# A change to a kernel

A Trainium2 kernel in raw Bass. Each change is traced through the code before it is run; then its result is given, and at the end why.

## The inputs

From the reference program:

~~~python
kernel_name = 'mk_conv_seq_d1_conv_nchw512_7d1596'
_drawn_inputs = setup_inputs
def setup_inputs(seed: int = 0):
    np.random.seed(seed)
    _w = jnp.asarray
    def _rec_inputs():
        import jax
        import jax.numpy as jnp
        _gk = jax.random.key(seed)
        x = 7.22e-05 + 1 * jax.random.normal(jax.random.fold_in(_gk, 1), (16, 512, 32, 32), jnp.float32)
        return x
    x = _rec_inputs()
    def _L0_conv_setup():
        import jax, jax.numpy as jnp
        import numpy as np
        B, C, H, W = (16, 512, 32, 32)
        GROUPS = 32
        EPS = 1e-05
        def _group_norm(x, w, b):
            Bs, Cs, Hs, Ws = x.shape
            xg = x.reshape(Bs, GROUPS, Cs // GROUPS, Hs, Ws)
            mean = xg.mean(axis=(2, 3, 4), keepdims=True)
            var = xg.var(axis=(2, 3, 4), keepdims=True)
            xn = (xg - mean) * jax.lax.rsqrt(var + EPS)
            xn = xn.reshape(Bs, Cs, Hs, Ws)
            return xn * w[None, :, None, None] + b[None, :, None, None]
        key = jax.random.key(seed)
        ks = jax.random.split(key, 7)
        s = 1.0 / np.sqrt(C)
        return {'x': jax.random.normal(ks[0], (B, C, H, W), dtype=jnp.float32), 'gn_w': jnp.ones((C,), dtype=jnp.float32), 'gn_b': jnp.zeros((C,), dtype=jnp.float32), 'qkv_w': jax.random.normal(ks[1], (3 * C, C), dtype=jnp.float32) * s, 'qkv_b': jnp.zeros((3 * C,), dtype=jnp.float32), 'proj_w': jax.random.normal(ks[2], (C, C), dtype=jnp.float32) * s, 'proj_b': jnp.zeros((C,), dtype=jnp.float32)}
    _L0_conv_all = _L0_conv_setup()
    _L0_conv_in = {k: v for k, v in _L0_conv_all.items() if k in ('gn_w', 'gn_b', 'qkv_w', 'qkv_b', 'proj_w', 'proj_b', )}
    del _L0_conv_all
    return {
        "x": x,
        "L0_conv_gn_w": _L0_conv_in["gn_w"],
        "L0_conv_gn_b": _L0_conv_in["gn_b"],
        "L0_conv_qkv_w": _L0_conv_in["qkv_w"],
        "L0_conv_qkv_b": _L0_conv_in["qkv_b"],
        "L0_conv_proj_w": _L0_conv_in["proj_w"],
        "L0_conv_proj_b": _L0_conv_in["proj_b"],
    }
def setup_inputs(seed=0):
    import zlib
    import numpy as np
    out = dict(_drawn_inputs(seed))
    spreads = {'L0_conv_gn_w': (1.0, 0.6),
     'L0_conv_gn_b': (0.0, 0.1),
     'L0_conv_qkv_b': (0.0, 0.1),
     'L0_conv_proj_b': (0.0, 0.1)}
    factors = {}
    for name, (base, spread) in spreads.items():
        noise = np.random.default_rng([zlib.crc32(name.encode()), seed]).standard_normal(out[name].shape)
        drawn = base * np.exp(spread * noise) if base else spread * noise
        out[name] = jnp.asarray(drawn.astype(out[name].dtype))
    for name, factor in factors.items():
        out[name] = (out[name] * factor).astype(out[name].dtype)
    return out
~~~

## The kernel

This version passes the check below. Parts that the changes do not touch are left out, as marked.

~~~python
from contextlib import ExitStack
import concourse.bass as bass
from concourse import mybir
P = 128
GROUPS = 32
EPS = 1e-5
ALU = mybir.AluOpType
ACT = mybir.ActivationFunctionType
F32 = mybir.dt.float32
F32R = mybir.dt.float32r
I32 = mybir.dt.int32
AX_X = mybir.AxisListType.X
RMAX = bass.bass_isa.ReduceOp.max
RADD = bass.bass_isa.ReduceOp.add
P1, P2, P3, P4, P5, P6, P7 = range(7)
def at(b, per_batch, k):
    return b * per_batch + k
def wait(eng, sem, value):
    if isinstance(value, int) and value <= 0:
        return
    eng.wait_ge(sem, value)
def group_norm_attention(nc, x, gn_w, gn_b, qkv_w, qkv_b, projT, proj_b, out):
    B, C, H, W = x.shape
    N = H * W
    CT = C // P
    NT = N // P
    CH = 512
    HC = C // 2
    GS = C // GROUPS
    SCALE = float(C) ** -0.5
    BANKS = 8
    assert C == CH and N == 2 * CH and CT == 4
# ... lines 33 to 36 left out
    G_ORDER = [(0, P1), (0, P5), (0, P6), (0, P2), (1, P1), (1, P5), (0, P4), (1, P6), (0, P3), (1, P2),
# ... lines 38 to 40 left out
    GH_ORDER = [(0, P1), (0, P7), (0, P6), (0, P2), (1, P1), (0, P4), (0, P3), (1, P7),
# ... lines 42 to 45 left out
    S_ORDER = [(0, P1), (0, P7), (0, P2), (1, P1), (0, P6), (1, P2), (1, P7), (1, P6), (0, P5), (1, P5),
# ... lines 47 to 49 left out
    H_ORDERS = [P1, P5, P6, P2, P4, P3, P7], [P1, P5, P2, P6, P4, P7, P3]
# ... lines 51 to 58 left out
    V_ORDER = [(0, P1), (1, P1), (0, P7), (0, P6), (1, P7), (1, P6), (0, P2), (1, P2), (0, P5), (1, P5),
# ... lines 60 to 75 left out
    with ExitStack() as ctx:
        def sb(name, shape, dt=F32):
            return ctx.enter_context(nc.sbuf_tensor(name, shape, dt))
        def sem(name):
            return ctx.enter_context(nc.semaphore(name))
        ps = ctx.enter_context(nc.psum_tensor("ps", [P, BANKS, CH], F32))
        with ExitStack() as early:
            wm_hi = early.enter_context(nc.sbuf_tensor("wm_hi", [P, 7, 2, HC], F32R))
            wm_lo = early.enter_context(nc.sbuf_tensor("wm_lo", [P, 7, 2, HC], F32R))
# ... lines 85 to 89 left out
        h_hi, h_lo = sb("h_hi", [P, 7, 2, CH], F32R), sb("h_lo", [P, 7, 2, CH], F32R)
# ... lines 91 to 94 left out
        with ExitStack() as early:
            g_hi = early.enter_context(nc.sbuf_tensor("g_hi", [P, 7, 2, CH], F32R))
            g_lo = early.enter_context(nc.sbuf_tensor("g_lo", [P, 7, 2, CH], F32R))
        v_hi, v_lo = sb("v_hi", [P, NT, C], F32R), sb("v_lo", [P, NT, C], F32R)
        pt_hi = sb("pt_hi", [P, NT, CH], F32R)
        xs_a = sb("xs_a", [P, 2, N])
        with ExitStack() as early:
            st = early.enter_context(nc.sbuf_tensor("st", [P, NT, 2, CH], F32))
        pt_lo = sb("pt_lo", [P, NT, 2, CH], F32R)
        xs_b = sb("xs_b", [P, 2, N])
        ob = sb("ob", [P, CT, CH])
        res = sb("res", [P, CT, CH])
        acc, tot = sb("acc", [P, 2, CH]), sb("tot", [P, 2, CH])
# ... lines 108 to 113 left out
        parts, cols = sb("parts", [P, 3 * CT, 2], F32R), sb("cols", [P, 2, 2, CT])
# ... lines 115 to 117 left out
        bn4 = bn[:, :, :, :].rearrange("p j a (s v) -> p j (a s) v", v=3)
        dmean, dsq, dvar = (sb(n, [P, CT, SUBS]) for n in ("dmean", "dsq", "dvar"))
        rstd, newt, c15 = (sb(n, [P, CT]) for n in ("rstd", "newt", "c15"))
        ha, hm, hb = (sb(n, [P, CT]) for n in ("ha", "hm", "hb"))
        few = sb("few", [P, 2, CH // P])
        sums_way = [nc.dram_tensor(f"sums_way{ch}", [CH], F32, kind="Internal").ap() for ch in range(2)]
        wm_keep = [nc.dram_tensor(f"wm_keep{k}", [P, 7 * C], F32, kind="Internal").ap() for k in range(2)]
        pv_keep = [nc.dram_tensor(f"pv_keep{k}", [P, 7 * C], F32, kind="Internal").ap() for k in range(2)]
# ... lines 126 to 132 stand in the diff
        pv_raw, pv_sum, pv_hid, pv_lod = sem("pv_raw"), sem("pv_sum"), sem("pv_hid"), sem("pv_lod")
        wm_kept, pv_kept, wm_in, pv_in = sem("wm_kept"), sem("pv_kept"), sem("wm_in"), sem("pv_in")
        vec_mm, vec_ev, vec_out = sem("vec_mm"), sem("vec_ev"), sem("vec_out")
        vec_in = [sem(f"vec_in{k}") for k in range(2)]
        bqkv_hid, bqkv_lod = sem("bqkv_hid"), sem("bqkv_lod")
        stat, first_coef, coef = sem("stat"), sem("first_coef"), sem("coef")
        h_full, h_sum, h_hid, h_lod = sem("h_full"), sem("h_sum"), sem("h_hid"), sem("h_lod")
        g_mm, g_seed, g_u4, g_sum = sem("g_mm"), sem("g_seed"), sem("g_u4"), sem("g_sum")
        g_p5, g_b11 = sem("g_p5"), sem("g_b11")
        g_hid, g_lod = sem("g_hid"), sem("g_lod")
        s_mm, s_seed, s_ev, s_add = sem("s_mm"), sem("s_seed"), sem("s_ev"), sem("s_add")
        s_out7 = sem("s_out7")
        maxed, max_all, shifted, exped = sem("maxed"), sem("max_all"), sem("shifted"), sem("exped")
        p_hid, p_lod, summed, sum_all, inverse = (sem(n) for n in ("p_hid", "p_lod", "summed", "sum_all", "inverse"))
        spread, few_inv, few_out = sem("spread"), sem("few_inv"), sem("few_out")
        v_mm, v_hid, v_lod = sem("v_mm"), sem("v_hid"), sem("v_lod")
        v_seed, v_out7, v_add = sem("v_seed"), sem("v_out7"), sem("v_add")
        o_mm, o_ev = sem("o_mm"), sem("o_ev")
        res0_in, res1_in, fin = sem("res0_in"), sem("res1_in"), sem("fin")
        scaled, done = sem("scaled"), sem("done")
        stored = [sem(f"stored{k}") for k in range(2)]
        last_in, last_off, last_seed, last_sum = (sem(n) for n in ("last_in", "last_off", "last_seed", "last_sum"))
        pool_at = sem("pool_at")
        def xs_tile(j):
            return (xs_a, xs_b)[j // 2][:, j % 2, :]
        def ob_tile(ch, j):
            if ch == 0:
                return ob[:, j, :]
            return xs_b[:, j // 2, (j % 2) * CH:(j % 2 + 1) * CH]
        A11, A12 = xs_a[:, :, 0:CH], xs_b[:, :, 0:CH]
        A21, A22 = xs_a[:, :, CH:N], xs_b[:, :, CH:N]
        hsum = res[:, 0:2, :]
        H_FROM = {P1: A11, P2: A12, P4: A22, P5: hsum, P6: hsum, P7: A21, P3: A22}
        G_SUMS = {(0, P6): st[:, 2, 0, :], (0, P4): st[:, 3, 0, :], (0, P5): st[:, 6, 0, :],
                  (1, P6): st[:, 7, 0, :], (1, P4): st[:, 2, 1, :], (1, P5): st[:, 3, 1, :]}
        G_P5 = [G_SUMS[0, P4], G_SUMS[1, P4]]
        G_B11 = [st[:, 6, 1, :], st[:, 7, 1, :]]
        def g_bank(s, what):
            return 4 * s + "aury".index(what)
        def g_from(s, p):
            if p in (P4, P5, P6):
                return G_SUMS[s, p]
            return ps[:, g_bank(s, {P1: "a", P2: "u", P3: "y", P7: "r"}[p]), :]
        def g_offset(s, p):
            if p in (P4, P5):
                return None
            return {P1: gbias[:, s:s + 1], P7: tbias[:, s:s + 1]}.get(p, gbias[:, 2 + s:3 + s])
        def s_bank(i, what):
            return 4 * i + "auye".index(what)
        def v_part(part, s):
            if part == "low":
                return res[:, s, :], (4 + s, slice(0, C))
            if part == "c11":
                return ps[:, s_bank(s % 2, "a"), 0:HC], (s, slice(0, HC))
            return ps[:, s_bank(s % 2, "u"), 0:HC], (s, slice(HC, C))
        def one_batch(view, b, js, ns):
            if isinstance(b, int):
                return view[b, :, js, ns]
            return view[bass.ds(b, 1), :, js, ns].rearrange("b p j n -> (b p) j n")
        def channel_stats(dve, b, part):
            j, half = divmod(part, 2)
            first = isinstance(b, int) and b == 0
            if first and part == 0:
                dve.wait_ge(x0a_in, 16)
            if first and part == CT:
                dve.wait_ge(x0b_in, 16)
            if not first and part == 0:
                dve.wait_ge(xa_copy_in, at(b, 16, 0))
            if not first and part == CT:
                dve.wait_ge(xb_in, at(b, 16, 0))
            src = xs_tile(j)[:, half * CH:(half + 1) * CH] if first or j >= 2 else ob[:, part, :]
# ... lines 204 to 215 left out
        def group_means(dve, b):
            k = 2 * CT
            if isinstance(b, int) and b == 0:
                dve.wait_ge(consts, 2)
# ... lines 220 to 224 left out
            nc.vector.tensor_tensor(dmean[:, :, :], bn4[:, :, :, 1],
                                    gmean.unsqueeze(2).broadcast_to([P, CT, SUBS]),
                                    ALU.subtract).then_inc(stat, 1)
# ... lines 228 to 239 left out
        def first_coefs(dve):
# ... lines 241 to 243 left out
            for _ in range(NEWTON):
# ... lines 245 to 249 left out
                nc.vector.scalar_tensor_tensor(out=rstd[:, :], in0=newt[:, :], scalar=1.5, in1=rstd[:, :],
                                               op0=ALU.subtract, op1=ALU.mult).then_inc(first_coef, 1)
# ... lines 252 to 258 left out
            nc.vector.tensor_tensor(hb[:, :], gnb[:, :], hm[:, :], ALU.subtract).then_inc(first_coef, 1)
        def norm_coefs(pool, b):
            pool.wait_ge(stat, at(b, STATS, STATS))
            k = -COEFS
            for _ in range(NEWTON):
# ... lines 264 to 267 left out
                nc.gpsimd.tensor_tensor(newt[:, :], c15[:, :], newt[:, :], ALU.subtract).then_inc(coef, 1)
# ... lines 269 to 276 left out
            nc.gpsimd.tensor_tensor(hb[:, :], gnb[:, :], hm[:, :], ALU.subtract).then_inc(coef, 1)
# ... lines 278 to 286 left out
        def h_hi_half(act, b, p):
            act.wait_ge(h_full, at(b, CT, 2 if p == P1 else CT))
            if p in (P5, P7, P6, P3):
                act.wait_ge(h_sum, hsum_at(b, p))
            nc.scalar.activation(h_hi[:, p, :, :], H_FROM[p], ACT.Copy).then_inc(h_hid, 1)
        def h_lo_half(dve, b, p):
            dve.wait_ge(h_hid, h_at(b, p))
            nc.vector.tensor_tensor(h_lo[:, p, :, :], H_FROM[p], h_hi[:, p, :, :].bitcast(F32),
                                    ALU.subtract).then_inc(h_lod, 1)
# ... lines 296 to 300 left out
        def h_s3(dve, b):
            dve.wait_ge(h_sum, hsum_at(b, P5))
            nc.vector.tensor_tensor(A21, A11, A21, ALU.subtract).then_inc(h_sum, 1)
        def h_s2(dve, b):
            dve.wait_ge(h_lod, h_at(b, P5))
            nc.vector.tensor_tensor(hsum, hsum, A11, ALU.subtract).then_inc(h_sum, 1)
        def h_s4(dve, b):
            dve.wait_ge(h_sum, hsum_at(b, P6))
# ... lines 309 to 321 stand in the diff
            nc.vector.tensor_tensor(obias[:, :], obias[:, :], bp[:, :], ALU.add).then_inc(vec_out, 1)
            dve.wait_ge(vec_out, 4)
        def h_rest(dve, b):
            h_lo_half(dve, b, P5)
            h_s2(dve, b)
            h_lo_half(dve, b, P2)
            h_lo_half(dve, b, P6)
            h_lo_half(dve, b, P4)
            h_s4(dve, b)
            h_lo_half(dve, b, P7)
            h_lo_half(dve, b, P3)
        def product(bank, lhs, rhs, first, last, seeded=False, cs=slice(0, CH)):
            (lh, ll), (rh, rl) = lhs, rhs
            nc.tensor.matmul(ps[:, bank, cs], lh, rh, start=first, stop=False, skip_group_check=seeded)
            nc.tensor.matmul(ps[:, bank, cs], lh, rl, start=False, stop=False, skip_group_check=seeded)
            return nc.tensor.matmul(ps[:, bank, cs], ll, rh, start=False, stop=last, skip_group_check=seeded)
# ... lines 338 to 344 stand in the diff
        PV_ORDER = [P1, P2, P3, P5, P7, P6, P4]
        pk_raw = [res[:, 2:4, :], ob[:, 2:4, :]]
        PB11, PB12 = pk_raw[0][:, :, 0:HC], pk_raw[0][:, :, HC:C]
        PB21, PB22 = pk_raw[1][:, :, 0:HC], pk_raw[1][:, :, HC:C]
        pk = {P1: PB11, P2: PB21, P3: PB22, P6: PB12, P5: quarter(xs_b[:, 1, 0:CH]),
                 P7: quarter(xs_b[:, 1, CH:N]), P4: quarter(tot[:, 1, :])}
        PV_FROM = [ps[:, 4:6, :], ps[:, 6:8, :]]
        wsum = [ob[:, k, :].rearrange("p (t c) -> p t c", t=2) for k in range(CT)]
        W11, W12 = ps[:, 0:2, 0:HC], ps[:, 0:2, HC:C]
        W21, W22 = ps[:, 2:4, 0:HC], ps[:, 2:4, HC:C]
        WT1, WT3, WT2, WT4 = wsum
        W12_OUT = WT4
        WM_FROM = [(P1, W11), (P2, W21), (P3, W22), (P5, WT1), (P6, WT2), (P7, WT3), (P4, WT4)]
# ... lines 358 to 363 left out
        def weight_product(pe):
            hi, lo = WS_HI[0], WS_LO[0]
            for t in range(CT):
                pe.wait_ge(ws_lod, 2 * t + 2)
                for j in range(CT):
                    js = slice(j * P, (j + 1) * P)
                    mm = product(j, (hi[:, 0, t, js], lo[:, 0, t, js]), (hi[:, 1, t, :], lo[:, 1, t, :]),
# ... lines 371 to 396 stand in the diff
                                 start=t == 0, stop=False)
                mm = nc.tensor.matmul(ps[0:2, bank, :], parts[:, first + t, :], WS_LO[pair][:, 1, t, :],
                                      start=False, stop=t == CT - 1)
            mm.then_inc(vec_mm, 1)
        def weight_hi(act, pair, t):
            for i, k in enumerate(PAIRS[pair]):
                act.wait_ge(w_in[k][t], 16)
                nc.scalar.activation(WS_HI[pair][:, i, t, :], RAW[pair][:, i, t, :], ACT.Copy).then_inc(ws_hid, 1)
        def weight_lo(eng, lod, pair, t, which=(0, 1)):
            for i in which:
                eng.wait_ge(ws_hid, (pair * CT + t) * 2 + i + 1)
                eng.tensor_tensor(WS_LO[pair][:, i, t, :], RAW[pair][:, i, t, :],
                                  WS_HI[pair][:, i, t, :].bitcast(F32), ALU.subtract).then_inc(lod, 1)
# ... lines 410 to 416 stand in the diff
            sp.dma_start(xs_b[:, :, :], xv[0, :, 2:4, :]).then_inc(x0b_in, 16)
            load_weights(sp, 1)
            offset_columns(sp, 0)
            sp.wait_ge(wm_lod, 7)
            for k, w in enumerate((wm_hi, wm_lo)):
                sp.dma_start(wm_keep[k], w[:, :, :, :].rearrange("p k t c -> p (k t c)").bitcast(F32)).then_inc(wm_kept, 16)
            offset_columns(sp, 1)
            sp.wait_ge(wm_kept, 32)
        def pool_setup(pool):
            for vec, src in ((gnw, gn_w), (gnb, gn_b), (bqkv, qkv_b), (bp, proj_b)):
                pool.dma_start(vec[:, :], src).then_inc(small_in, 16)
            nc.gpsimd.memset(c15[:, :], 1.5).then_inc(consts, 1)
            nc.gpsimd.memset(chan[:, :], 0.0).then_inc(consts, 1)
            nc.gpsimd.memset(ones[:, :], 1.0).then_inc(consts, 1)
            pool.wait_ge(small_in, 4 * 16)
            pool.wait_ge(bqkv_hid, 1)
            nc.gpsimd.tensor_tensor(parts[:, :, 1], bqkv[:, :], parts[:, :, 0].bitcast(F32),
                                    ALU.subtract).then_inc(bqkv_lod, 1)
            for t in range(POOL_TILES):
                if t == 1:
                    pool.wait_ge(first_coef, FIRST_COEFS)
                weight_lo(pool, ws_lod_pool, 1, t)
            pool.wait_ge(consts, 3)
# ... lines 440 to 454 stand in the diff
                wait(act, wm_sum, k - 2)
                nc.scalar.activation(wm_hi[:, p, :, :], src, ACT.Copy).then_inc(wm_hid, 1)
        def wm_lower(dve, ks):
            for k in ks:
                p, src = WM_FROM[k]
                dve.wait_ge(wm_hid, k + 1)
                nc.vector.tensor_tensor(wm_lo[:, p, :, :], src, wm_hi[:, p, :, :].bitcast(F32),
                                        ALU.subtract).then_inc(wm_lod, 1)
        def act_setup(act):
            for t in range(CT):
                weight_hi(act, 0, t)
            act.wait_ge(small_in, 4 * 16)
            nc.scalar.activation(parts[:, :, 0], bqkv[:, :], ACT.Copy).then_inc(bqkv_hid, 1)
            weight_hi(act, 1, 0)
# ... lines 469 to 476 stand in the diff
            normalize(act, 0, 1)
            h_hi_half(act, 0, P1)
            normalize(act, 0, 2)
# ... lines 480 to 485 stand in the diff
                channel_stats(dve, 0, part)
            group_means(dve, 0)
# ... lines 488 to 505 stand in the diff
            wm_lower(dve, range(4, 6))
            h_lo_half(dve, 0, P6)
            h_lo_half(dve, 0, P2)
            wm_lower(dve, range(6, 7))
            scores_offset(dve)
        def pe_batch(pe, b, nxt):
            first = isinstance(b, int) and b == 0
            def g_product(s, p):
                if s == 0:
                    pe.wait_ge(h_lod, h_at(b, p))
                if (s, p) == G_ORDER[0]:
                    if not first:
                        pe.wait_ge(wm_in, at(b, 32, 0))
                if p == P1 and not first:
# ... lines 520 to 527 stand in the diff
                    pe.wait_ge(o_ev, at(b, 2 * CT, O_EV[4 * s + 2] - 2 * CT))
                if p in (P6, P2):
                    pe.wait_ge(g_seed, at(b, 4, 2 * s + 1))
                if p == P4:
                    pe.wait_ge(g_u4, at(b, 2, s + 1))
                if p in (P3, P7):
                    pe.wait_ge(g_seed, at(b, 4, 2 * s + 2))
                what = {P1: "a", P2: "a", P6: "u", P3: "u", P5: "r", P4: "r", P7: "y"}[p]
                js = slice(s * P, (s + 1) * P)
                for t in range(2):
                    mm = product(g_bank(s, what), (wm_hi[:, p, t, js], wm_lo[:, p, t, js]),
                                 (h_hi[:, p, t, :], h_lo[:, p, t, :]), p in (P1, P5) and t == 0,
                                 t == 1, seeded=True)
                mm.then_inc(g_mm, 1)
            def s_product(r, i, p):
# ... lines 543 to 545 left out
                if p == P1:
# ... lines 547 to 562 left out
                what = {P1: "a", P2: "a", P6: "u", P5: "u", P3: "u", P4: "y", P7: "e"}[p]
                ms = slice(s * P, (s + 1) * P)
                for t in range(2):
                    mm = product(s_bank(i, what), (h_hi[:, p, t, ms], h_lo[:, p, t, ms]),
                                 (g_hi[:, p, t, :], g_lo[:, p, t, :]), p in (P1, P7) and t == 0,
                                 t == 1, seeded=True)
                mm.then_inc(s_mm, 1)
            def v_product(r, i, p):
                s = 2 * r + i
                if (r, i, p) == (0, 0, P1):
                    if first:
# ... lines 574 to 576 left out
                if p == P1:
# ... lines 578 to 592 left out
                what = {P1: "a", P2: "a", P6: "u", P5: "u", P3: "u", P4: "y", P7: "e"}[p]
                ms = slice(s * P, (s + 1) * P)
                for t in range(2):
                    mm = product(s_bank(i, what), (h_hi[:, p, t, ms], h_lo[:, p, t, ms]),
                                 (pv_hi[:, p, t, :], pv_lo[:, p, t, :]), p in (P1, P7) and t == 0,
                                 t == 1, seeded=True, cs=slice(0, HC))
                mm.then_inc(v_mm, 1)
# ... lines 600 to 609 left out
            def outputs(ch):
                for m in range(NT):
# ... lines 612 to 614 left out
                    for j in (0, 3, 2, 1):
                        js = slice(j * P, (j + 1) * P)
                        if m == 0:
                            bank_left(ch, j)
                        mm = product(4 * ch + j, (v_hi[:, m, js], v_lo[:, m, js]),
                                     (pt_hi[:, m, :], pt_lo[:, m, ch, :]), m == 0, m == NT - 1)
                    mm.then_inc(o_mm, 1)
            def outputs_by_tile():
                def some(bank, j, ms, seeded=False):
                    js = slice(j * P, (j + 1) * P)
                    for m in ms:
                        if j == 0:
                            pe.wait_ge(p_lod, at(b, 2 * Q, Q + m // 2 + 1))
                        mm = product(bank, (v_hi[:, m, js], v_lo[:, m, js]), (pt_hi[:, m, :], pt_lo[:, m, 1, :]),
                                     m == 0 and not seeded, m == NT - 1, seeded=seeded)
                    return mm
                for q in range(NT // 4):
                    for j in range(CT - 1):
                        if q == 0:
                            bank_left(1, j)
                        some(CT + j, j, range(2 * q, 2 * q + 2))
                for j in range(CT - 1):
                    some(CT + j, j, range(NT // 2, NT)).then_inc(o_mm, 1)
                pe.wait_ge(last_seed, 1)
                some(0, CT - 1, range(NT), seeded=True).then_inc(o_mm, 1)
# ... lines 640 to 649 stand in the diff
                    s_product(r, i, p)
            for r in range(2):
                for i, p in V_ORDER:
                    v_product(r, i, p)
            outputs(0)
            if nxt is not None:
                outputs(1)
            else:
                outputs_by_tile()
        def act_batch(act, b, nxt, before):
            def pv_hi_half(p):
                nc.scalar.activation(pv_hi[:, p, :, :], pk[p], ACT.Copy).then_inc(pv_hid, 1)
            def g_seed_u(s):
                act.wait_ge(g_mm, at(b, GN, G_AT[s, P1]))
                if before is not None:
                    act.wait_ge(o_ev, at(b, 2 * CT, O_EV[4 * s + 1] - 2 * CT))
                nc.scalar.activation(ps[:, g_bank(s, "u"), :], ps[:, g_bank(s, "a"), :],
                                     ACT.Copy).then_inc(g_seed, 1)
            def g_seed_y(s):
                act.wait_ge(g_u4, at(b, 2, s + 1))
                if before is not None:
                    act.wait_ge(o_ev, at(b, 2 * CT, O_EV[4 * s + 3] - 2 * CT))
                nc.scalar.activation(ps[:, g_bank(s, "y"), :], ps[:, g_bank(s, "u"), :],
                                     ACT.Copy).then_inc(g_seed, 1)
            def g_p5_out(s):
                act.wait_ge(g_mm, at(b, GN, G_AT[s, P5]))
                nc.scalar.activation(G_P5[s], ps[:, g_bank(s, "r"), :], ACT.Copy).then_inc(g_p5, 1)
            def g_b11_out(s):
                act.wait_ge(g_mm, at(b, GN, G_AT[s, P2]))
                nc.scalar.activation(G_B11[s], ps[:, g_bank(s, "a"), :], ACT.Copy).then_inc(g_b11, 1)
            def g_hi_half(s, p):
                if p in (P4, P5, P6):
                    act.wait_ge(g_sum, at(b, 6, GSUM_AT[s, p]))
                else:
                    act.wait_ge(g_mm, at(b, GN, G_AT[s, {P1: P2, P2: P3, P3: P7, P7: P4}[p]]))
                off = g_offset(s, p)
                if off is None:
                    nc.scalar.activation(g_hi[:, p, s, :], g_from(s, p), ACT.Copy).then_inc(g_hid, 1)
                else:
                    nc.scalar.activation(g_hi[:, p, s, :], g_from(s, p), ACT.Identity, bias=off).then_inc(g_hid, 1)
            def s_seed_u(r, i):
                act.wait_ge(s_mm, at(b, SN, S_AT[r, i, P1]))
                if r == 0:
                    act.wait_ge(g_lod, at(b, 14, GH_AT[i, P4]))
                else:
                    act.wait_ge(s_ev, at(b, 8, 2 + i + 1))
                nc.scalar.activation(ps[:, s_bank(i, "u"), :], ps[:, s_bank(i, "a"), :],
                                     ACT.Copy).then_inc(s_seed, 1)
            def s_seed_y(r, i):
# ... lines 699 to 703 left out
                nc.scalar.activation(ps[:, s_bank(i, "y"), :], ps[:, s_bank(i, "u"), :],
                                     ACT.Copy).then_inc(s_seed, 1)
            def s_p7(r, i):
                act.wait_ge(s_mm, at(b, SN, S_AT[r, i, P7]))
                nc.scalar.activation(st[:, 4 + 2 * r + i, 0, :], ps[:, s_bank(i, "e"), :],
                                     ACT.Copy).then_inc(s_out7, 1)
            def s_c11(r, i):
                act.wait_ge(s_mm, at(b, SN, S_AT[r, i, P2]))
                nc.scalar.activation(st[:, 2 * r + i, 0, :], ps[:, s_bank(i, "a"), :], ACT.Copy).then_inc(s_ev, 1)
            def s_c12(r, i):
                act.wait_ge(s_mm, at(b, SN, S_AT[r, i, P3]))
                nc.scalar.activation(st[:, 2 * r + i, 1, :], ps[:, s_bank(i, "u"), :], ACT.Copy).then_inc(s_ev, 1)
            def v_seed_u(r, i):
                act.wait_ge(v_mm, at(b, VN, V_MM[r, i, P1]))
# ... lines 718 to 721 left out
                nc.scalar.activation(ps[:, s_bank(i, "u"), 0:HC], ps[:, s_bank(i, "a"), 0:HC],
                                     ACT.Copy).then_inc(v_seed, 1)
            def v_seed_y(r, i):
# ... lines 725 to 729 left out
                nc.scalar.activation(ps[:, s_bank(i, "y"), 0:HC], ps[:, s_bank(i, "u"), 0:HC],
                                     ACT.Copy).then_inc(v_seed, 1)
            def v_p7(r, i):
                act.wait_ge(v_mm, at(b, VN, V_MM[r, i, P7]))
                if (r, i) == (0, 0):
                    if before is None:
# ... lines 736 to 738 left out
                nc.scalar.activation(res[:, 2 * r + i, 0:HC], ps[:, s_bank(i, "e"), 0:HC],
                                     ACT.Copy).then_inc(v_out7, 1)
            def v_hi_half(part, s):
# ... lines 742 to 746 left out
                nc.scalar.activation(v_hi[:, m, cs], src, ACT.Copy).then_inc(v_hid, 1)
            def exponentials(ch, q):
                act.wait_ge(shifted, at(b, 2 * Q, ch * Q + q + 1))
                ms = slice(2 * q, 2 * q + 2)
                nc.scalar.activation(st[:, ms, ch, :], st[:, ms, ch, :], ACT.Exp, scale=SCALE).then_inc(exped, 1)
            def p_hi_half(ch, q):
# ... lines 753 to 756 left out
                nc.scalar.activation(pt_hi[:, ms, :], st[:, ms, ch, :], ACT.Copy).then_inc(p_hid, 1)
            g_seed_u(0)
            if before is None:
                h_hi_half(act, b, P5)
                wm_upper(act, range(5, 7))
                act.wait_ge(wp_mm, 2 * CT)
                nc.scalar.activation(pk_raw[0], PV_FROM[0], ACT.Copy).then_inc(pv_raw, 1)
                h_hi_half(act, b, P6)
                h_hi_half(act, b, P2)
            g_p5_out(0)
            if before is None:
                offset_rows_out(act, 1, O_BANK)
                h_hi_half(act, b, P4)
                act.wait_ge(wm_lod, 7)
                nc.scalar.activation(pk_raw[1], PV_FROM[1], ACT.Copy).then_inc(pv_raw, 1)
            g_seed_y(0)
            g_b11_out(0)
            if before is None:
                act.wait_ge(pv_raw, 1)
                g_seed_u(1)
                h_hi_half(act, b, P3)
                g_p5_out(1)
                act.wait_ge(vec_out, 2)
                g_hi_half(0, P1)
                h_hi_half(act, b, P7)
            else:
                g_hi_half(0, P1)
                g_seed_u(1)
                g_p5_out(1)
            g_hi_half(0, P7)
            g_hi_half(0, P6)
            g_seed_y(1)
            g_hi_half(0, P2)
            g_b11_out(1)
            g_hi_half(1, P1)
            g_hi_half(0, P4)
            g_hi_half(0, P3)
            g_hi_half(1, P7)
            g_hi_half(1, P2)
            if before is None:
                s_seed_u(0, 0)
            g_hi_half(0, P5)
            g_hi_half(1, P6)
            if before is not None:
                s_seed_u(0, 0)
# ... lines 802 to 821 stand in the diff
            s_p7(0, 1)
            s_seed_y(0, 1)
            if before is None:
                act.wait_ge(pv_sum, 4)
                for p in PV_ORDER[3:]:
                    pv_hi_half(p)
            s_c12(0, 0)
            s_c12(0, 1)
            s_seed_u(1, 0)
            s_p7(1, 0)
            s_c11(1, 0)
            s_seed_u(1, 1)
            s_seed_y(1, 0)
            s_c11(1, 1)
            s_p7(1, 1)
# ... lines 837 to 881 left out
            if nxt is not None:
                act.wait_ge(v_mm, at(b, VN, VN))
                h_hi_half(act, nxt, P1)
# ... lines 885 to 893 left out
        def dve_batch(dve, b, nxt, before):
            def g_u4_sum(s):
                dve.wait_ge(g_mm, at(b, GN, G_AT[s, P6]))
                dve.wait_ge(g_p5, at(b, 2, s + 1))
                nc.vector.tensor_tensor(ps[:, g_bank(s, "u"), :], ps[:, g_bank(s, "u"), :], G_P5[s],
                                        ALU.add).then_inc(g_u4, 1)
            def g_t2(s):
                dve.wait_ge(g_mm, at(b, GN, G_AT[s, P4]))
                dve.wait_ge(g_b11, at(b, 2, s + 1))
                nc.vector.tensor_tensor(G_SUMS[s, P6], ps[:, g_bank(s, "r"), :], G_B11[s],
                                        ALU.add).then_inc(g_sum, 1)
            def g_t4(s):
                dve.wait_ge(g_mm, at(b, GN, G_AT[s, P3]))
                dve.wait_ge(g_sum, at(b, 6, GSUM_AT[s, P6]))
                nc.vector.tensor_tensor(G_SUMS[s, P4], ps[:, g_bank(s, "u"), :], G_SUMS[s, P6],
                                        ALU.subtract).then_inc(g_sum, 1)
            def g_t1(s):
                dve.wait_ge(g_mm, at(b, GN, G_AT[s, P7]))
                dve.wait_ge(g_sum, at(b, 6, GSUM_AT[s, P6]))
                nc.vector.tensor_tensor(G_SUMS[s, P5], ps[:, g_bank(s, "y"), :], G_SUMS[s, P6],
                                        ALU.subtract).then_inc(g_sum, 1)
            def g_lo_half(s, p):
                dve.wait_ge(g_hid, at(b, 14, GH_AT[s, p]))
                off = g_offset(s, p)
                if off is None:
                    nc.vector.tensor_tensor(g_lo[:, p, s, :], g_from(s, p), g_hi[:, p, s, :].bitcast(F32),
                                            ALU.subtract).then_inc(g_lod, 1)
                else:
                    nc.vector.scalar_tensor_tensor(out=g_lo[:, p, s, :], in0=g_from(s, p), scalar=off,
                                                   in1=g_hi[:, p, s, :].bitcast(F32), op0=ALU.add,
                                                   op1=ALU.subtract).then_inc(g_lod, 1)
# ... lines 925 to 927 left out
            def divided(ch, j):
# ... lines 929 to 935 left out
                nc.vector.tensor_tensor(ob_tile(ch, j), ps[:, 4 * ch + j, :], tot[:, ch, :], ALU.mult).then_inc(o_ev, 1)
# ... lines 937 to 942 left out
            def values_operands(dve):
                dve.wait_ge(pv_raw, 2)
                dve.wait_ge(h_lod, HN)
                nc.vector.tensor_tensor(pk[P5], PB12, PB11, ALU.subtract).then_inc(pv_sum, 1)
                nc.vector.tensor_tensor(pk[P7], PB22, PB12, ALU.subtract).then_inc(pv_sum, 1)
                dve.wait_ge(pv_sum, 2)
                nc.vector.tensor_tensor(pk[P6], PB22, pk[P5], ALU.subtract).then_inc(pv_sum, 1)
                dve.wait_ge(pv_sum, 3)
                nc.vector.tensor_tensor(pk[P4], PB21, pk[P6], ALU.subtract).then_inc(pv_sum, 1)
                dve.wait_ge(pv_sum, 4)
            def values_lower(dve, ks):
                for k in ks:
                    p = PV_ORDER[k]
                    dve.wait_ge(pv_hid, k + 1)
                    nc.vector.tensor_tensor(pv_lo[:, p, :, :], pk[p], pv_hi[:, p, :, :].bitcast(F32),
                                            ALU.subtract).then_inc(pv_lod, 1)
            def s_c22(r, i):
                dve.wait_ge(s_mm, at(b, SN, S_AT[r, i, P5]))
                dve.wait_ge(s_out7, at(b, 4, 2 * r + i + 1))
                nc.vector.tensor_tensor(st[:, 4 + 2 * r + i, 1, :], ps[:, s_bank(i, "u"), :],
                                        st[:, 4 + 2 * r + i, 0, :], ALU.add).then_inc(s_add, 1)
            def s_c21(r, i):
                dve.wait_ge(s_mm, at(b, SN, S_AT[r, i, P4]))
                nc.vector.tensor_tensor(st[:, 4 + 2 * r + i, 0, :], ps[:, s_bank(i, "y"), :],
                                        st[:, 4 + 2 * r + i, 0, :], ALU.add).then_inc(s_add, 1)
            count = [0]
            def running_max(ch, m, other=None):
# ... lines 970 to 976 left out
                elif before is not None:
                    dve.wait_ge(sum_all, at(b, 2, ch + 1 - 2))
                count[0] += 1
                nc.vector.tensor_tensor(acc[:, ch, :], acc[:, ch, :] if other is None else st[:, other, ch, :],
                                        st[:, m, ch, :], ALU.max).then_inc(maxed, 1)
            def shift(ch, q):
                dve.wait_ge(max_all, at(b, 2, ch + 1))
                ms = slice(2 * q, 2 * q + 2)
                nc.vector.tensor_tensor(st[:, ms, ch, :], st[:, ms, ch, :],
                                        tot[:, ch, :].unsqueeze(1).broadcast_to([P, 2, CH]),
                                        ALU.subtract).then_inc(shifted, 1)
            def running_sum(ch, q):
                dve.wait_ge(exped, at(b, 2 * Q, ch * Q + q + 1))
                for m in (2 * q, 2 * q + 1):
# ... lines 991 to 994 left out
                    nc.vector.tensor_tensor(acc[:, ch, :], acc[:, ch, :] if m > 1 else st[:, 0, ch, :],
                                            st[:, m, ch, :], ALU.add).then_inc(summed, 1)
            def p_lo_half(ch, q):
# ... lines 998 to 1000 left out
                nc.vector.tensor_tensor(pt_lo[:, ms, ch, :], st[:, ms, ch, :], pt_hi[:, ms, :].bitcast(F32),
                                        ALU.subtract).then_inc(p_lod, 1)
            def v_c22(r, i):
# ... lines 1004 to 1006 left out
                nc.vector.tensor_tensor(low[:, HC:C], ps[:, s_bank(i, "u"), 0:HC], low[:, 0:HC],
                                        ALU.add).then_inc(v_add, 1)
            def v_c21(r, i):
                dve.wait_ge(v_mm, at(b, VN, V_MM[r, i, P4]))
                low = res[:, 2 * r + i, :]
                nc.vector.tensor_tensor(low[:, 0:HC], ps[:, s_bank(i, "y"), 0:HC], low[:, 0:HC],
                                        ALU.add).then_inc(v_add, 1)
            def v_lo_half(part, s):
                dve.wait_ge(v_hid, at(b, VPN, V_HI_AT[part, s]))
                src, (m, cs) = v_part(part, s)
                nc.vector.tensor_tensor(v_lo[:, m, cs], src, v_hi[:, m, cs].bitcast(F32),
                                        ALU.subtract).then_inc(v_lod, 1)
            def last_tile(ch, j, k):
                nc.vector.tensor_tensor(ps[:, 4 * ch + j, :], ps[:, 4 * ch + j, :], tot[:, ch, :],
# ... lines 1021 to 1023 left out
                nc.vector.scalar_tensor_tensor(out=to, in0=ps[:, 4 * ch + j, :], scalar=obias[:, j:j + 1],
                                               in1=to, op0=ALU.add, op1=ALU.add).then_inc(done, 1)
            def last_outputs():
                last = CT - 1
# ... lines 1028 to 1034 left out
                nc.vector.tensor_tensor(ps[:, 0, :], ob_tile(1, last), tot[:, 1, :], ALU.mult).then_inc(last_seed, 1)
# ... lines 1036 to 1040 left out
                nc.vector.tensor_tensor(ob[:, 0, :], ps[:, CT, :], tot[:, 1, :], ALU.mult).then_inc(scaled, 1)
                for j in range(1, last):
# ... lines 1043 to 1045 left out
                nc.vector.tensor_tensor(ob_tile(1, last), ps[:, 0, :], tot[:, 1, :], ALU.mult).then_inc(done, 1)
            if before is not None:
# ... lines 1048 to 1050 left out
            if before is None:
# ... lines 1052 to 1056 left out
            g_lo_half(0, P1)
# ... lines 1058 to 1063 left out
            g_lo_half(1, P1)
# ... lines 1065 to 1077 left out
            if before is not None:
# ... lines 1079 to 1084 left out
            if before is not None:
# ... lines 1086 to 1088 left out
            if before is None:
# ... lines 1090 to 1094 left out
            if before is not None:
# ... lines 1096 to 1172 left out
            if nxt is not None:
                h_s1(dve, nxt)
                h_s3(dve, nxt)
                h_lo_half(dve, nxt, P1)
# ... lines 1177 to 1185 left out
        def pool_batch(pool, b, nxt, before):
            def max_over_partitions(ch):
                if before is None and ch == 0:
                    pool.wait_ge(changed, 1)
# ... lines 1190 to 1192 left out
                nc.gpsimd.partition_all_reduce(tot[:, ch, :], acc[:, ch, :], P, RMAX).then_inc(max_all, 1)
            def sum_over_partitions(ch):
                pool.wait_ge(summed, at(b, 2 * (NT - 1), (ch + 1) * (NT - 1)))
                pool.sem_inc(pool_at, 1)
                nc.gpsimd.partition_all_reduce(tot[:, ch, :], acc[:, ch, :], P, RADD).then_inc(sum_all, 1)
# ... lines 1198 to 1207 left out
        def sums_inverted(sp, b, ch, seeded=False):
# ... lines 1209 to 1216 left out
        def sp_batch(sp, b, nxt, before):
            lo, hi = slice(0, CH), slice(CH, N)
# ... lines 1219 to 1222 left out
            if before is not None:
                sp.wait_ge(h_lod, at(b, HN, HN))
                sp.dma_start(res[:, :, :], one_batch(xv, before, slice(0, CT), lo)).then_inc(res0_in, 16)
            if before is not None:
                load_values_operands()
            if before is not None:
                sp.wait_ge(fin, at(b, 2 * CT, CT - 2 * CT))
                sp.dma_start(res[:, :, :], one_batch(xv, before, slice(0, CT), hi)).then_inc(res1_in, 16)
                sp.dma_start(one_batch(ov, before, slice(0, CT), lo), ob[:, :, :]).then_inc(stored[0], 16)
                sp.wait_ge(fin, at(b, 2 * CT, 0))
                sp.dma_start(one_batch(ov, before, slice(0, CT), hi),
# ... lines 1234 to 1240 left out
            if before is not None:
                sp.wait_ge(stored[1], at(b, 16, 0))
            if nxt is not None:
                sp.dma_start(xs_b[:, :, :], one_batch(xv, nxt, slice(2, 4), slice(0, N))).then_inc(xb_in, 16)
                if before is None:
# ... lines 1246 to 1250 left out
                if before is None:
# ... lines 1252 to 1256 left out
            else:
                sp.dma_start(xs_b[:, :, :].rearrange("p k (h n) -> p (k h) n", h=2), xv[b, :, :, hi]).then_inc(last_in, 16)
                sp.wait_ge(v_lod, at(b, VPN, VPN))
                sp.dma_start(res[:, :, :], xv[b, :, :, lo]).then_inc(last_in, 16)
# ... lines 1261 to 1263 left out
                sp.dma_start(ov[b, :, :, lo], res[:, :, :]).then_inc(stored[0], 16)
                for j in (1, 0, 2, 3):
# ... lines 1266 to 1269 left out
                    sp.dma_start(ov[b, :, j, hi], ob_tile(1, j)).then_inc(stored[1], 16)
# ... lines 1271 to 1287 left out
        def _(pe):
            pe_setup(pe)
            batches(pe, lambda eng, b, nxt, before: pe_batch(eng, b, nxt))
# ... lines 1291 to 1316 left out
~~~

## The check

Each version is built for the chip and then run in the instruction-level simulator with its race detector on. The run must end, and the outputs must be finite and agree with the reference within bounds. A version can fail by a data race, a semaphore race, a deadlock, NaN or inf, wrong values, a read of memory that it has not written, or a refusal by the build. The simulator fills memory that was never written with NaN and refuses most reads of bytes that still belong to an earlier tile.

## Change 1, to the kernel above

~~~diff
--- before.py
+++ after.py
@@ -126,7 +126,7 @@
         x0a_in, x0b_in, small_in = sem("x0a_in"), sem("x0b_in"), sem("small_in")
         xa_in, xa_copy_in, xb_in = sem("xa_in"), sem("xa_copy_in"), sem("xb_in")
         w_in = [[sem(f"w_in{k}{t}") for t in range(CT)] for k in range(4)]
-        consts, changed = sem("consts"), sem("changed")
+        consts, zeroed, changed = sem("consts"), sem("zeroed"), sem("changed")
         ws_hid, ws_lod, ws_lod_pool = sem("ws_hid"), sem("ws_lod"), sem("ws_lod_pool")
         wp_mm = sem("wp_mm")
         wm_out, wm_sum, wm_hid, wm_lod = sem("wm_out"), sem("wm_sum"), sem("wm_hid"), sem("wm_lod")
@@ -309,13 +309,13 @@
             dve.wait_ge(h_lod, h_at(b, P4))
             nc.vector.tensor_tensor(A22, A12, hsum, ALU.subtract).then_inc(h_sum, 1)
         def scores_offset(dve):
-            dve.wait_ge(vec_in[0], 2 * 16)
+            dve.wait_ge(vec_in[0], 2 * CT * 16)
             nc.vector.tensor_tensor(gbias[:, :], cols[:, 0, 0, :], cols[:, 0, 1, :], ALU.add).then_inc(vec_out, 1)
             dve.wait_ge(vec_out, 1)
             nc.vector.tensor_tensor(tbias[:, :], gbias[:, 2:4], gbias[:, 0:2], ALU.subtract).then_inc(vec_out, 1)
             dve.wait_ge(vec_out, 2)
         def output_offset(dve):
-            dve.wait_ge(vec_in[1], 2 * 16)
+            dve.wait_ge(vec_in[1], 2 * CT * 16)
             dve.wait_ge(small_in, 4 * 16)
             nc.vector.tensor_tensor(obias[:, :], cols[:, 1, 0, :], cols[:, 1, 1, :], ALU.add).then_inc(vec_out, 1)
             dve.wait_ge(vec_out, 3)
@@ -338,7 +338,9 @@
         WQ, WK, WV, WPT = range(4)
         PAIRS = ((WQ, WK), (WV, WPT))
         RAW, WS_HI, WS_LO = (raw0, raw1), (ws0_hi, ws1_hi), (ws0_lo, ws1_lo)
-        U_BANK, O_BANK = 7, 4
+        U_BANK, O_BANK = 7, 3
+        WARM = 10
+        zeros = acc[:, 0, 0:CH // 2].bitcast(mybir.dt.bfloat16)
         POOL_TILES = 3
         def quarter(row):
             return row.rearrange("p (t c) -> p t c", t=2)
@@ -371,26 +373,27 @@
                                  t == 0, t == CT - 1)
                     if t == CT - 1:
                         mm.then_inc(wp_mm, 1)
-        def values_product(pe, t, lower):
+        def values_upper(pe, t, js):
+            hi = WS_HI[1]
+            pe.wait_ge(ws_hid, 2 * (CT + t) + 2)
+            for j in js:
+                if t == 0 and CT + j == U_BANK:
+                    pe.wait_ge(vec_ev, 1)
+                nc.tensor.matmul(ps[:, CT + j, :], hi[:, 0, t, j * P:(j + 1) * P], hi[:, 1, t, :],
+                                 start=t == 0, stop=False)
+        def values_lower_pass(pe, t, i):
             hi, lo = WS_HI[1], WS_LO[1]
-            if not lower:
-                pe.wait_ge(ws_hid, 2 * (CT + t) + 2)
-            elif t < POOL_TILES:
-                pe.wait_ge(ws_lod_pool, 2 * t + 2)
+            if t < POOL_TILES:
+                pe.wait_ge(ws_lod_pool, 2 * t + i + 1)
             else:
-                pe.wait_ge(ws_lod, 2 * (CT - POOL_TILES + t) + 2)
+                pe.wait_ge(ws_lod, 2 * (CT - POOL_TILES + t) + i + 1)
+            last = (t, i) == (CT - 1, 1)
             for j in range(CT):
                 js = slice(j * P, (j + 1) * P)
-                bank = ps[:, CT + j, :]
-                if lower:
-                    nc.tensor.matmul(bank, hi[:, 0, t, js], lo[:, 1, t, :], start=False, stop=False)
-                    mm = nc.tensor.matmul(bank, lo[:, 0, t, js], hi[:, 1, t, :], start=False, stop=t == CT - 1)
-                    if t == CT - 1:
-                        mm.then_inc(wp_mm, 1)
-                else:
-                    if t == 0 and CT + j == U_BANK:
-                        pe.wait_ge(vec_ev, 1)
-                    nc.tensor.matmul(bank, hi[:, 0, t, js], hi[:, 1, t, :], start=t == 0, stop=False)
+                lhs, rhs = (hi, lo) if i else (lo, hi)
+                mm = nc.tensor.matmul(ps[:, CT + j, :], lhs[:, 0, t, js], rhs[:, 1, t, :], start=False, stop=last)
+                if last:
+                    mm.then_inc(wp_mm, 1)
         def offset_rows(pe, pair, first, bank):
             for t in range(CT):
                 nc.tensor.matmul(ps[0:2, bank, :], parts[:, first + t, :], WS_HI[pair][:, 1, t, :],
@@ -410,7 +413,9 @@
         def offset_columns(sp, k):
             sp.wait_ge(vec_ev, k + 1)
             for r in range(2):
-                sp.dma_start(cols[:, k, r, :], st[r:r + 1, k, 0, :].rearrange("o (p j) -> o p j", p=P)).then_inc(vec_in[k], 16)
+                for j in range(CT):
+                    sp.dma_start(cols[:, k, r, j:j + 1],
+                                 st[r:r + 1, k, 0, j * P:(j + 1) * P].rearrange("o (p k) -> o p k", p=P)).then_inc(vec_in[k], 16)
         def sp_setup(sp):
             load_weights(sp, 0)
             sp.dma_start(xs_a[:, :, :], xv[0, :, 0:2, :]).then_inc(x0a_in, 16)
@@ -440,15 +445,25 @@
             pool.wait_ge(h_lod, HN)
             nc.gpsimd.partition_all_reduce(tot[:, 0, 0:P], ones[:, :], P, RMAX).then_inc(changed, 1)
         def pe_setup(pe):
+            pe.wait_ge(zeroed, 1)
+            for k in range(WARM):
+                nc.tensor.matmul(ps[:, U_BANK, :], zeros[:, 0:P], zeros, start=True, stop=True)
             weight_product(pe)
             pe.wait_ge(bqkv_lod, 1)
             offset_rows(pe, 0, 0, U_BANK)
-            for t, lower in ((0, False), (1, False), (0, True), (2, False), (3, False), (1, True)):
-                values_product(pe, t, lower)
+            for js in (range(0, CT - 1), range(CT - 1, CT)):
+                for t in range(2):
+                    values_upper(pe, t, js)
+            values_lower_pass(pe, 0, 0)
+            values_lower_pass(pe, 0, 1)
+            values_upper(pe, 2, range(CT))
+            values_upper(pe, 3, range(CT))
+            for t in (1, 2):
+                values_lower_pass(pe, t, 0)
+                values_lower_pass(pe, t, 1)
         def offset_rows_out(act, k, bank):
             act.wait_ge(vec_mm, k + 1)
-            nc.scalar.activation(st[0:2, k, 0, :].rearrange("r (p j) -> r j p", p=P),
-                                 ps[0:2, bank, :].rearrange("r (j p) -> r j p", p=P), ACT.Copy).then_inc(vec_ev, 1)
+            nc.scalar.activation(st[0:2, k, 0, :], ps[0:2, bank, :], ACT.Copy).then_inc(vec_ev, 1)
         def wm_upper(act, ks):
             for k in ks:
                 p, src = WM_FROM[k]
@@ -469,8 +484,8 @@
             weight_hi(act, 1, 1)
             act.wait_ge(wp_mm, CT)
             nc.scalar.activation(W12_OUT, W12, ACT.Copy).then_inc(wm_out, 1)
+            offset_rows_out(act, 0, U_BANK)
             wm_upper(act, range(0, 3))
-            offset_rows_out(act, 0, U_BANK)
             weight_hi(act, 1, 2)
             weight_hi(act, 1, 3)
             normalize(act, 0, 0)
@@ -480,6 +495,7 @@
             normalize(act, 0, 3)
             wm_upper(act, range(3, 5))
         def dve_setup(dve):
+            nc.vector.memset(zeros, 0.0).then_inc(zeroed, 1)
             for t in range(CT):
                 weight_lo(dve, ws_lod, 0, t)
             for part in range(2 * CT):
@@ -488,18 +504,18 @@
             group_variances(dve, 0)
             first_coefs(dve)
             dve.wait_ge(wm_hid, 3)
+            wm_lower(dve, range(0, 2))
             nc.vector.tensor_tensor(WT1, W12_OUT, W11, ALU.subtract).then_inc(wm_sum, 1)
             dve.wait_ge(wm_sum, 1)
             nc.vector.tensor_tensor(WT2, W22, WT1, ALU.subtract).then_inc(wm_sum, 1)
             nc.vector.tensor_tensor(WT3, W22, W12_OUT, ALU.subtract).then_inc(wm_sum, 1)
-            dve.wait_ge(wm_sum, 3)
-            nc.vector.tensor_tensor(WT4, WT2, W21, ALU.subtract).then_inc(wm_sum, 1)
-            wm_lower(dve, range(0, 2))
+            wm_lower(dve, range(2, 3))
             h_lo_half(dve, 0, P1)
-            wm_lower(dve, range(2, 3))
             weight_lo(dve, ws_lod, 1, CT - 1, (0,))
             h_s1(dve, 0)
             weight_lo(dve, ws_lod, 1, CT - 1, (1,))
+            dve.wait_ge(wm_sum, 3)
+            nc.vector.tensor_tensor(WT4, WT2, W21, ALU.subtract).then_inc(wm_sum, 1)
             wm_lower(dve, range(3, 4))
             h_lo_half(dve, 0, P5)
             h_s2(dve, 0)
@@ -520,8 +536,10 @@
                     pe.wait_ge(o_ev, at(b, 2 * CT, O_EV[4 * s] - 2 * CT))
                 if s == 0 and first:
                     pe.wait_ge(wm_lod, WM_AT[p])
+                if (s, p) == (0, P1) and first:
+                    pe.wait_ge(wm_sum, 1)
                 if (s, p) == (1, P1) and first:
-                    pe.wait_ge(vec_ev, 2)
+                    pe.wait_ge(pv_raw, 1)
                 if (s, p) == (1, P5) and first:
                     pe.wait_ge(pv_raw, 2)
                 if p == P5 and not first:
@@ -640,10 +658,9 @@
             for s, p in G_ORDER:
                 g_product(s, p)
                 if first and (s, p) == (0, P1):
-                    values_product(pe, 2, True)
-                    values_product(pe, 3, True)
-                if first and (s, p) == (0, P5):
-                    pe.wait_ge(pv_raw, 1)
+                    values_lower_pass(pe, 3, 0)
+                    values_lower_pass(pe, 3, 1)
+                    pe.wait_ge(wm_sum, 4)
                     offset_rows(pe, 1, 2 * CT, O_BANK)
             for r in range(2):
                 for i, p in S_ORDER:
@@ -802,20 +819,21 @@
             g_hi_half(1, P4)
             g_hi_half(1, P3)
             if before is None:
+                s_seed_u(0, 1)
+            s_p7(0, 0)
+            if before is None:
+                act.wait_ge(vec_in[0], 2 * CT * 16)
+                act.wait_ge(vec_in[1], 2 * CT * 16)
+            s_c11(0, 0)
+            if before is not None:
+                s_seed_u(0, 1)
+            g_hi_half(1, P5)
+            if before is None:
                 act.wait_ge(pv_raw, 2)
                 act.wait_ge(wm_kept, 32)
                 act.wait_ge(g_mm, GN)
                 pv_hi_half(P1)
-            s_p7(0, 0)
-            if before is None:
-                act.wait_ge(vec_in[0], 2 * 16)
-                act.wait_ge(vec_in[1], 2 * 16)
-            s_c11(0, 0)
-            s_seed_u(0, 1)
-            if before is None:
                 pv_hi_half(P2)
-            g_hi_half(1, P5)
-            if before is None:
                 pv_hi_half(P3)
             s_seed_y(0, 0)
             s_c11(0, 1)
~~~

### Trace

1. Hunks, in order.
- New semaphore `zeroed`.
- `scores_offset` and `output_offset` wait for `2 * CT * 16` = 128 on `vec_in[k]`.
- `O_BANK` goes 4 to 3; `WARM = 10`; `zeros` is a bf16 view of `acc[:, 0, 0:256]`.
- `values_product` is split into `values_upper` and `values_lower_pass`.
- `offset_columns` makes 8 DMAs of `[P, 1]` instead of 2.
- `pe_setup` gains ten warm matmuls into bank 7 and a new pass order; `offset_rows_out` copies straight.
- `act_setup` moves `offset_rows_out(act, 0, U_BANK)` before `wm_upper(0..2)`.
- `dve_setup` gains a memset and reorders WT1 to WT4 against `wm_lower`.
- `g_product` waits for `wm_sum` 1 at (0,P1) and for `pv_raw` 1, no longer `vec_ev` 2, at (1,P1).
- The batch loop runs tile 3's low passes, waits `wm_sum` 4, then writes the offset rows to bank 3.
- `act_batch` reorders `s_seed_u(0, 1)`, `s_p7`, the `pv_hi_half` calls and `g_hi_half(1, P5)`.

2. Warm matmuls. 256 fp32 are 1024 bytes, so the view is 512 bf16; `zeros[:, 0:P]` is 128 stationary columns and the output is 512 fp32, one bank. The bytes are written by DVE's memset before PE passes `pe.wait_ge(zeroed, 1)`. The next printed writer of `acc` is `running_max`, fed by score products PE issues far later. Bank 7 is next written by PE itself, with `start=t == 0` in `offset_rows`. Whether the unprinted allocations overlay `acc` cannot be seen.

3. Offset layout. Before, `st` held element j*128+p at p*4+j, and the DMA unpacked it. Now `st[r, k, 0, j*128+p]` is natural order and each DMA puts it in `cols[p, k, r, j]`. For j=3, p=127 the source is 511, in bounds. The values match. The source view is `[1, 128, 1]` against `[128, 1]`, the same rank relation as the old pair. Eight DMAs times 16 make 128; both offset functions and both ACT waits use the full total, so no partial count is trusted.

4. Value products, counts. `values_upper(0)` needs `ws_hid` 10, `(1)` needs 12; ACT issues both before its `wp_mm` wait. Column j=3 at t=0 waits `vec_ev` 1 before taking bank 7 from the offset row. `values_lower_pass(0, 0)` waits `ws_lod_pool` 1 and reads `lo[:, 0]`; `(0, 1)` waits 2 and reads `lo[:, 1]`: this is Pool's i order. For t=2 the waits are 5 and 6. For t=3 they are 2*(1+3)+1 = 9 and 10 on `ws_lod`, after pair 0's eight increments. Each bank starts once at t=0, and only pass (3,1) increments `wp_mm`, four times, to 8. Every tile's three products appear.

5. Does moving tile 2's low passes into setup make a cycle? Pool's tile 2 needs `first_coef` (already needed by tile 1 in setup) and `ws_hid` 14, which ACT gives after `wm_upper(0..2)`, where `wait(act, wm_sum, k - 2)` is skipped for k at most 2. ACT's earlier `offset_rows_out` needs `vec_mm` 1, which PE posts after `bqkv_lod`, which depends on an earlier ACT copy. No edge runs back.

6. DVE reorder. WT1 reads W11 (banks 0, 1) after `wm_lower(0..1)`, so `wm_lod` 1 no longer covers it; the new `wm_sum` 1 wait at (0,P1) does, before bank 0 is overwritten. ACT's seed of bank 1 follows that product through `g_mm`. WT4 overwrites `W12_OUT`, the same tile; its readers WT1 and WT3 are behind `dve.wait_ge(wm_sum, 3)`. WT4 reads W21 in banks 2 and 3, and PE touches those only after `pe.wait_ge(wm_sum, 4)`. The lower passes for W21 and W22 precede WT4 on DVE; the Trainium skill's PSUM page states that VectorE's queue is strict FIFO. ACT's reads are behind DVE's `wm_hid` 3.

7. Could PE waiting for WT4 stall? WT4 needs `h_lo_half(P1)`, two `weight_lo` calls needing `ws_hid` 15 and 16, and `h_s1`. ACT's setup supplies these and waits only for `wm_sum` 1 and 2 at k=3, 4, both posted earlier. `h_lo_half(P5)` needs ACT past `g_seed_u(0)`, so past (0,P1), which PE issues before waiting on `wm_sum` 4. ACT's k=5, 6 need 3 and 4. That closes.

8. Bank 3 reuse. The offset matmul writes partitions 0:2 with `start` at t=0; ACT copies it out, then on the same queue runs `g_seed_y(0)` over bank 3. Product (0,P7) accumulates there with start False onto an ACT seed. Are the written bits set on partitions 2 to 31? The weight product had set them all; the two-row start clears quadrant 0. By the Trainium skill's PSUM page, any matmul write sets its columns' bits on all 32 partitions of the written quadrant. All 512 columns are written, so the bits are set again and P7 adds to the seed. Under bits kept per element with a quadrant-wide clear, partitions 2 to 31 would lose the seed; the page's measured rule rejects that. The old bank 4 took a full start at (1,P1), so this dependence is new.

9. Bank 4. It now holds only PV data, read by the copy that posts `pv_raw` 1; (1,P1) waits for it. Bank 6 still waits `pv_raw` 2. ACT reaches the first copy after `wp_mm` 8, whose passes precede (0,P5) on PE.

10. ACT batch reorder. `s_seed` order stays u0, u1, y0; `s_ev` and `g_hid` orders are unchanged; later batches keep their old sequence. `s_seed_u(0, 1)` waits the fourth score product and `g_lod` of (1,P4), whose high half is already issued. The `vec_in` waits still precede `s_c11(0, 0)`, which overwrites the offset row in `st`. `pv_hi_half(P1)` keeps `pv_raw`, `wm_kept` and `g_mm` waits and now follows `g_hi_half(1, P5)`. DVE's placement of `values_lower` is left out, so a cycle there is neither shown nor excluded.

11. No fault follows from the printed lines. The riskiest access is P7's accumulation in bank 3 after the two-row start; the quadrant-wide bit setting closes it, with ACT's queue order from `offset_rows_out` to `g_seed_y(0)`. The forecast is a pass; the residual risk is wrong values from those bits, or a stall in the hidden DVE order.

Verdict before the run: it passes the check (chance of passing: 75 in 100).

### Result

The version failed with a data race.

~~~text
RaceCondition: Single-core race (core 0)
WRITE(ps) without proper synchronization with prior op READ(ps) which is Activation instruction #38, but this WRITE is only synchronized with Activation instructions through #37.
Prior Instruction I-2935 : ACT Activation wait:S[vec_mm]>=2 out=[dt.float32@st_set+1024:[[8192, 2], [1, 512]]] in=[dt.float32@ps_set+1536:[[4096, 2], [1, 512]], 0, 1, 0] func=ActivationFunctionType.Copy  update:S[vec_ev]++1
Current Instruction I-2941 : ACT Activation wait:S[g_u4]>=1 out=[dt.float32@ps_set+1536:[[4096, 128], [1, 512]]] in=[dt.float32@ps_set+512:[[4096, 128], [1, 512]], 0, 1, 0] func=ActivationFunctionType.Copy  update:S[g_seed]++1
~~~

## Trying a fix

The message sets a write of `ps` against Activation read #38, with synchronization only through #37. I-2935 waits `vec_mm` 2 and reads bank 3, partitions 0:2: `offset_rows_out(act, 1, O_BANK)`. I-2941 waits `g_u4` 1 and writes all of bank 3: `g_seed_y(0)`. `g_u4` 1 comes from `g_u4_sum(0)`, whose `g_p5` 1 wait reaches back only to `g_p5_out(0)`, issued just before the read. Steps 8 and 11 took ACT's queue order as enough. `O_BANK` going from 4 to 3 set it off. The repair must order the seed after the read's completion, which posts `vec_ev` 2. A wait in `g_seed_y`, first batch and s 0 only, supplies that and keeps bank 3. Among the printed bank reuses, bank 4 has its `pv_raw` wait and banks 0, 2 their `wm_sum` waits.

~~~diff
--- before.py
+++ after.py
@@ -685,4 +685,6 @@
             def g_seed_y(s):
                 act.wait_ge(g_u4, at(b, 2, s + 1))
+                if before is None and s == 0:
+                    act.wait_ge(vec_ev, 2)
                 if before is not None:
                     act.wait_ge(o_ev, at(b, 2 * CT, O_EV[4 * s + 3] - 2 * CT))
~~~

`vec_ev` reaches 2 only when the second offset copy completes, and that copy is already ahead of the seed on ACT, so the wait orders the pair and adds no cycle. `vec_ev` is raised only by the two setup copies, so the count is exact. What remains is the seed's survival in partitions 2 to 31 after the two-row start, and a later fault in the reordered score stage. A pass is likelier than either. Chance of passing: 74 in 100.

The patched version passed the check.

The run confirms the missing order and shows no further fault; no chip ran it. The patch cures the fault and keeps bank 3 and the new pass order. It gives up only the freedom of `g_seed_y(0)` to start before the offset copy completes, in the first batch. The run ended with correct values, so the seed and the reordered score stage stood, though no hunk was tested alone. Only the first of the two offset copies is in setup: the second, `offset_rows_out(act, 1, O_BANK)`, stands in `act_batch` under `before is None`. That these two alone raise `vec_ev` is read from the printed lines; parts of the kernel are left out.

## Why change 1 failed

The deciding rule comes from the race message: the detector does not take ACT's issue order as ordering a PSUM write after an earlier read; a wait or an explicit drain must. Before the change, bank 4's next writer was PE's (1,P1), behind `pe.wait_ge(vec_ev, 2)`.

On a chip harm is unlikely: the Trainium skill's PSUM page calls ScalarE's queue strict FIFO and its ScalarE page measures back-to-back overlap near 93 ns, with two full copies in between. No chip was run.

The trace in hindsight. Step 8 found the exact pair, then closed it with "ACT copies it out, then on the same queue runs `g_seed_y(0)` over bank 3". It went on to examine the written bits and took queue order as completion order. Step 11 repeated this.

Step 9 checked what replaced `vec_ev` 2 for bank 4, but did not ask who now waits for that increment, the one that the moved read itself posts.

The code showed the needed form: `act.wait_ge(pv_raw, 1)` before `g_seed_u(1)` is ACT waiting on its own increment, so that the copy of banks 4 and 5 ends before bank 5 is overwritten.

Step 6 also leaned on FIFO order, but there PE waits `wm_sum` 4, posted by the later WT4 on the readers' own engine. The patched version keeps that arrangement and passes.

To carry over. When a change moves a PSUM result to another bank, find the bank's next writer and trace its semaphore waits back to the reader's own increment or that of a later compute instruction of the reader's engine, even when reader and writer share an engine. A wait that reaches only the instruction before the read does not cover it.
